# A change to a kernel

A Trainium2 kernel in Tile for eight cores. Each change is traced through the code before it is run; then its result is given, and at the end why.

## The inputs

From the reference program:

~~~python
kernel_name = 'mk_adaln_d1_jaxref_r4_11f3d8'
~~~

The reference program's inputs, by name, type and shape, before any split over the cores:

~~~text
L0_attn_hidden_states: bfloat16 [4, 1024, 512]
L0_attn_q_w: bfloat16 [512, 512]
L0_attn_q_b: bfloat16 [512]
L0_attn_k_w: bfloat16 [32, 512]
L0_attn_k_b: bfloat16 [32]
L0_attn_v_w: bfloat16 [32, 512]
L0_attn_v_b: bfloat16 [32]
L0_attn_o_w: bfloat16 [512, 512]
L0_attn_o_b: bfloat16 [512]
L0_ffn_SU_ug: bfloat16 [512]
L0_ffn_SU_dp: bfloat16 [2048]
L0_ffn_Wscale_ug: bfloat16 [4096]
L0_ffn_Wscale_dp: bfloat16 [512]
L0_ffn_W_up: bfloat16 [2048, 512]
L0_ffn_W_gate: bfloat16 [2048, 512]
L0_ffn_W_down: bfloat16 [512, 2048]
L0_c: bfloat16 [4, 512]
L0_wmod: bfloat16 [512, 3072]
~~~

## The kernel

This version passes the check below.

~~~python
import math
from contextlib import ExitStack
import ml_dtypes
import numpy as np
import concourse.bass as bass
from concourse import mybir
BF = mybir.dt.bfloat16
F32 = mybir.dt.float32
AF = mybir.ActivationFunctionType
OP = mybir.AluOpType
AX = mybir.AxisListType
def input_shard_spec():
    ab = ("core_a", "core_b")
    abh = ("core_a", "core_b", "hbm")
    return {
        "L0_attn_hidden_states": (ab, None, None),
        "L0_wmod": (None, abh),
        "L0_ffn_W_up": (abh, None),
        "L0_ffn_W_gate": (abh, None),
        "L0_ffn_W_down": (abh, None),
    }
def _had(n):
    h = np.array([[1.0]])
    while h.shape[0] < n:
        h = np.block([[h, h], [h, -h]])
    return h
def _consts():
    ident = np.eye(128)
    h128 = _had(128)
    a4 = np.zeros((128, 128))
    h4 = _had(4)
    for i in range(32):
        for c in range(4):
            for c2 in range(4):
                a4[i * 4 + c, c2 * 32 + i] = h4[c, c2]
    a16 = np.zeros((128, 128))
    h16 = _had(16)
    for d in range(8):
        for c in range(16):
            for c2 in range(16):
                a16[d * 16 + c, c2 * 8 + d] = h16[c, c2]
    k = np.arange(128)
    tri = (k[:, None] <= k[None, :]).astype(np.float64)
    return np.concatenate([ident, h128, a4, a16, tri], axis=1).astype(ml_dtypes.bfloat16)
def _flags():
    f = np.zeros((2, 128, 4))
    for p in range(2):
        for s in range(4):
            f[p, :, s] = 1.0 if (s % 2 == 1) == (p == 0) else 0.0
    return f.astype(ml_dtypes.bfloat16)
OWN = ([0, 3, 4, 7], [1, 2, 5, 6])
def kernel(tc, ins, outs):
    nc = tc.nc
    x_in = ins["L0_attn_hidden_states"]
    out = outs[0]
    pid = nc.partition_id()
    par = pid % 2
    cst_d = nc.inline_tensor(_consts(), name="cst_tab")
    flg_d = nc.inline_tensor(_flags(), name="flg_tab")
    with (
        ExitStack() as stack,
        tc.sbuf_pool(name="w", bufs=1) as P,
        tc.sbuf_pool(name="work", bufs=2) as W,
        tc.psum_pool(name="pS", bufs=2) as PS,
        tc.psum_pool(name="pA", bufs=1) as PA,
        tc.psum_pool(name="pM", bufs=3) as PM,
    ):
        def mm(name, dtype=F32, shape=None):
            return PM.tile(shape or [128, 512], dtype, name=name, tag="mm")
        cst = P.tile([128, 640], BF, name="cst")
        ident = cst[:, 0:128]
        h128 = cst[:, 128:256]
        a4 = cst[:, 256:384]
        a16 = cst[:, 384:512]
        tri = cst[:, 512:640]
        crow = P.tile([4, 512], BF, name="crow")
        wm = P.tile([128, 4, 384], BF, name="wm")
        xo = P.tile([128, 4, 512], BF, name="xo")
        xt = P.tile([128, 4, 512], BF, name="xt")
        kvw = P.tile([64, 512], BF, name="kvw")
        qw = P.tile([128, 4, 512], BF, name="qw", tag="t4")
        NR = 65
        rows = P.tile([NR, 128], BF, name="rows")
        vbr = P.tile([1, 32], BF, name="vbr")
        flg = P.tile([128, 4], BF, name="flg")
        raw = P.tile([128, 3, 8, 128], BF, name="raw", tag="t6")
        ow = P.tile([128, 4, 512], BF, name="ow")
        modx = P.tile([128, 8, 8], F32, name="modx")
        wug = [P.tile([128, 8, 2, 4, 128], BF, name=f"wug{h}") for h in range(2)]
        wdn = P.tile([128, 8, 16, 64], BF, name="wdn")
        gat = [P.tile([128, 8, 512], BF, name=f"gat{s}") for s in range(4)]
        cc = stack.enter_context(tc.collective(
            replica_groups=[list(range(8))],
            shared_outs=[modx[:], wug[0][:], wug[1][:], wdn[:]] + [g[:] for g in gat], sems=8))
        stack.enter_context(tc.manual_schedule(engines={
            mybir.EngineType.PE, mybir.EngineType.Activation, mybir.EngineType.DVE,
            mybir.EngineType.Pool, mybir.EngineType.SP}))
        ones = P.tile([128, 128], BF, name="ones")
        nc.vector.memset(ones[:], 1.0)
        warm = P.tile([128, 8], F32, name="warm")
        nc.scalar.activation(warm[:], ones[:, 0:8], AF.Tanh)
        mine_mod = P.tile([128, 8, 8], F32, name="mine_mod")
        nc.vector.memset(mine_mod[:], 0.0)
        vx = P.tile([128, 8, 33], BF, name="vx")
        vm = P.tile([128, 4, 33], BF, name="vm")
        nc.vector.memset(vx[:, :, 32:33], 1.0)
        mhalf = P.tile([128, 4], F32, name="mhalf")
        nc.vector.memset(mhalf[:], -0.5)
        own_t = [par, 3 - par, par + 4, 7 - par]
        oth_t = [1 - par, par + 2, 5 - par, par + 6]
        nc.sync.dma_start(out=crow[:], in_=ins["L0_c"][:, :])
        nc.sync.dma_start(out=cst[:], in_=cst_d[:, :])
        nc.sync.dma_start(out=wm[:], in_=ins["L0_wmod"].rearrange("(k p) n -> p k n", p=128))
        for s in range(4):
            nc.sync.dma_start(out=xo[:, s, :], in_=x_in[0, bass.ds(own_t[s] * 128, 128), :])
        nc.sync.dma_start(out=kvw[0:32, :], in_=ins["L0_attn_k_w"][:, :])
        nc.sync.dma_start(out=kvw[32:64, :], in_=ins["L0_attn_v_w"][:, :])
        nc.sync.dma_start(out=qw[:], in_=ins["L0_attn_q_w"].rearrange("(k p) n -> p k n", p=128))
        def raw_src(n):
            return ins[n][:, :].flatten().rearrange("(g q p) -> q g p", q=128, p=128)
        r0 = 0
        for n, k in (("L0_attn_q_b", 4), ("L0_ffn_SU_ug", 4), ("L0_ffn_SU_dp", 16), ("L0_attn_o_b", 4),
                     ("L0_ffn_Wscale_dp", 4), ("L0_ffn_Wscale_ug", 32)):
            q = nc.sync if k == 32 or n == "L0_ffn_SU_dp" else nc.gpsimd
            q.dma_start(out=rows[r0:r0 + k, :], in_=ins[n].rearrange("(c p) -> c p", p=128))
            r0 += k
        kb_row = ins["L0_attn_k_b"].rearrange("(o n) -> o n", o=1)
        nc.gpsimd.dma_start(out=rows[64:65, :].rearrange("o (g n) -> o g n", g=4),
                            in_=kb_row.unsqueeze(1).to_broadcast([1, 4, 32]))
        nc.sync.dma_start(out=vbr[:], in_=ins["L0_attn_v_b"].rearrange("(o n) -> o n", o=1))
        for s in range(4):
            nc.sync.dma_start(out=xt[:, s, :], in_=x_in[0, bass.ds(oth_t[s] * 128, 128), :])
        for h in range(2):
            for i, n in enumerate(("L0_ffn_W_up", "L0_ffn_W_gate")):
                nc.sync.dma_start(out=raw[:, i, 4 * h:4 * h + 4, :], in_=raw_src(n)[:, 4 * h:4 * h + 4, :])
        nc.sync.dma_start(out=raw[:, 2, :, :], in_=raw_src("L0_ffn_W_down"))
        nc.sync.dma_start(out=ow[:], in_=ins["L0_attn_o_w"].rearrange("(k p) n -> p k n", p=128))
        nc.sync.dma_start(out=flg[:], in_=flg_d[bass.ds(par, 1), :, :].rearrange("o p f -> p (o f)"))
        pcT = mm("pcT", BF, [128, 4, 4])
        for k in range(4):
            nc.tensor.transpose(pcT[:, k, :], crow[:, 128 * k:128 * k + 128], ident[0:4, 0:4])
        cth = P.tile([128, 4, 4], F32, name="cth")
        nc.scalar.activation(cth[:], pcT[:], AF.Tanh, scale=0.5)
        csT = P.tile([128, 4, 4, 2], BF, name="csT")
        nc.vector.scalar_tensor_tensor(csT[:], cth[:].unsqueeze(3).to_broadcast([128, 4, 4, 2]), 1.0,
                                       pcT[:].unsqueeze(3).to_broadcast([128, 4, 4, 2]), OP.add, OP.mult)
        pmod = mm("pmod", shape=[128, 3, 8])
        for j in range(3):
            for k in range(4):
                nc.tensor.matmul(pmod[:, j, :], wm[:, k, 128 * j:128 * j + 128], csT[:, k, :, :],
                                 start=(k == 0), stop=(k == 3))
        modc = P.tile([128, 24], F32, name="modc")
        SA, CA, GA, SB, CB, GB = (4 * v for v in range(6))
        class LN:
            def __init__(self, n):
                self.n = n
                self.mv = W.tile([128, 4, 2], F32, name="mv", bufs=3)
                self.rs = W.tile([128, 4], F32, name="rs", bufs=3)
                self.nm = W.tile([128, 4], F32, name="nm", bufs=3)
            def stat(self, i, src):
                st = W.tile([128, 6], F32, name="st", bufs=4)
                nc.vector.bn_stats(st[:], src)
                nc.vector.bn_aggr(self.mv[:, i, :], st[:])
            def root(self, a, b):
                ve = W.tile([128, 4], F32, name="ve", bufs=3)
                nc.vector.tensor_scalar(ve[:, a:b], self.mv[:, a:b, 1], 1e-5, 0.0, OP.add, OP.add)
                nc.gpsimd.tensor_tensor(out=self.rs[:, a:b], in0=ve[:, a:b], in1=mhalf[:, a:b], op=OP.pow)
            def neg(self, a, b):
                nc.vector.scalar_tensor_tensor(self.nm[:, a:b], self.mv[:, a:b, 0], -1.0, self.rs[:, a:b],
                                               OP.mult, OP.mult)
            def act(self, i, dst, src):
                nc.scalar.activation(dst, src, AF.Identity, bias=self.nm[:, i:i + 1], scale=self.rs[:, i:i + 1])
            def dve(self, i, dst, src):
                nc.vector.tensor_scalar(dst, src, self.mv[:, i, 0:1], self.rs[:, i:i + 1], OP.subtract, OP.mult)
        xn = P.tile([128, 8, 512], BF, name="xn", tag="t8a")
        hT = P.tile([128, 4, 1024], BF, name="hT", tag="t8b")
        lo, lt = LN(4), LN(4)
        lo.stat(0, xo[:, 0, :])
        nc.vector.tensor_scalar(mine_mod[:, :, 0:3], pmod[:].rearrange("p j s -> p s j"), 0.5, 0.0, OP.mult, OP.add)
        inc = cc.remote_dma_broadcast_einops(modx[:], mine_mod[:], remote_sem=cc.sems[0],
                                             rearrange="R p S f -> S p R f")
        cc.wait_inc(cc.sems[0], inc, acquire=[modx[:]])
        lo.stat(1, xo[:, 1, :])
        lo.root(0, 2)
        lo.stat(2, xo[:, 2, :])
        lo.stat(3, xo[:, 3, :])
        lo.root(2, 4)
        lo.dve(0, xn[:, 0, :], xo[:, 0, :])
        lo.dve(1, xn[:, 1, :], xo[:, 1, :])
        lo.dve(2, xn[:, 2, :], xo[:, 2, :])
        lo.dve(3, xn[:, 3, :], xo[:, 3, :])
        def heat(n):
            dum = mm("dum")
            for _ in range(n):
                nc.tensor.matmul(dum[:], ones[:], cst[:, 0:512], start=True, stop=True)
        qwT = P.tile([128, 4, 512], BF, name="qwT")
        kwT = P.tile([128, 4, 4, 32], BF, name="kwT")
        vwT = P.tile([128, 4, 32], BF, name="vwT")
        def qw_t(k):
            pt = mm("ptq", BF, [128, 1024])
            for o in range(4):
                nc.tensor.transpose(pt[:, 128 * o:128 * o + 128], qw[:, o, 128 * k:128 * k + 128], ident)
            nc.scalar.copy(qwT[:, k, :], pt[:, 0:512])
        heat(5)
        pk = mm("pk", BF, [128, 1024])
        for k in range(4):
            nc.tensor.transpose(pk[:, 64 * k:64 * k + 64], kvw[:, 128 * k:128 * k + 128], ident[0:64, 0:64])
        pkv = pk[:, 0:256].rearrange("p (k t f) -> p k t f", k=4, t=2)
        nc.scalar.copy(vwT[:], pkv[:, :, 1, :])
        nc.scalar.copy(kwT[:], pkv[:, :, 0, :].unsqueeze(2).to_broadcast([128, 4, 4, 32]))
        heat(3)
        for k in range(4):
            qw_t(k)
        prow = mm("prow", BF, [128, 1024])
        nc.tensor.transpose(prow[:, 0:NR], rows[:], ident[0:NR, 0:NR])
        cols = P.tile([128, NR], F32, name="cols")
        pvb = PA.tile([128, 32], F32, name="pvb", tag="pa")
        nc.tensor.matmul(pvb[:], ones[0:1, :], vbr[:], start=True, stop=True)
        vbb = P.tile([128, 32], F32, name="vbb")
        lt.stat(0, xt[:, 0, :])
        nc.vector.tensor_copy(out=cols[:], in_=prow[:, 0:NR])
        QB, SUG, SDP, OB, WSD, WSU, WSG, KB = 0, 4, 8, 24, 28, 32, 48, 64
        nc.vector.tensor_copy(out=vbb[:], in_=pvb[:])
        mine_dn = P.tile([128, 16, 64], BF, name="mine_dn")
        mine_ug = [P.tile([128, 2, 4, 128], BF, name=f"mine_ug{h}") for h in range(2)]
        def prep_ug(h):
            for i in range(2):
                p1 = mm("p1", shape=[128, 4, 128])
                for g in range(4):
                    nc.tensor.matmul(p1[:, g, :], raw[:, i, 4 * h + g, :], a4, start=True, stop=True)
                s1 = W.tile([128, 4, 4, 32], BF, name="s1")
                s1v, p1v = s1[:].rearrange("p c g i -> p g c i"), p1[:].rearrange("p g (c i) -> p g c i", c=4)
                if h == 0:
                    nc.scalar.copy(s1v, p1v)
                else:
                    nc.vector.tensor_copy(out=s1v, in_=p1v)
                yield
                p2 = mm("p2", shape=[128, 4, 128])
                nc.tensor.matmul(p2[:], h128, s1[:], start=True, stop=True)
                nc.vector.tensor_tensor(out=mine_ug[h][:, i, :, :], in0=p2[:],
                                        in1=sus[:, 0:4].unsqueeze(2).to_broadcast([128, 4, 128]), op=OP.mult)
                yield
            inc = cc.remote_dma_broadcast_einops(
                wug[h][:].rearrange("p r a c n -> p r (a c n)"), mine_ug[h][:].rearrange("p a c n -> p (a c n)"),
                remote_sem=cc.sems[1 + h], repeat="R p f -> S p R f")
            cc.wait_inc(cc.sems[1 + h], inc, acquire=[wug[h][:]])
            yield
        def prep_dn():
            for g4 in range(2):
                p1 = mm("p1", shape=[128, 4, 128])
                for g in range(4):
                    nc.tensor.matmul(p1[:, g, :], raw[:, 2, 4 * g4 + g, :], a16, start=True, stop=True)
                s1d = W.tile([128, 4, 128], BF, name="s1d")
                nc.vector.tensor_copy(out=s1d[:], in_=p1[:])
                yield
                p3 = mm("p3", shape=[128, 4, 16, 8])
                nc.tensor.matmul(p3[:], h128, s1d[:], start=True, stop=True)
                nc.vector.tensor_tensor(
                    out=mine_dn[:].rearrange("p c (g d) -> p g c d", d=8)[:, 4 * g4:4 * g4 + 4, :, :],
                    in0=p3[:],
                    in1=sus[:, 4:20].unsqueeze(1).unsqueeze(3).to_broadcast([128, 4, 16, 8]), op=OP.mult)
                yield
            inc = cc.remote_dma_broadcast_einops(
                wdn[:].rearrange("p r c n -> p r (c n)"), mine_dn[:].rearrange("p c n -> p (c n)"),
                remote_sem=cc.sems[3], repeat="R p f -> S p R f")
            cc.wait_inc(cc.sems[3], inc, acquire=[wdn[:]])
            yield
        qT = P.tile([128, 4, 512], BF, name="qT")
        kT = P.tile([128, 1024], BF, name="kT")
        def xn_t(half):
            pts = [PS.tile([128, 2, 512], BF, name="pth", tag="ps") for _ in range(2)]
            for s in range(4):
                for c in range(4):
                    nc.tensor.transpose(pts[c // 2][:, c % 2, 128 * s:128 * s + 128],
                                        xn[:, 4 * half + s, 128 * c:128 * c + 128], ident)
            return pts
        def h_evac(half, pts, act):
            for ch in range(4):
                dst, src = hT[:, ch, 512 * half:512 * half + 512], pts[ch // 2][:, ch % 2, :]
                if (ch < 2) == act:
                    if act:
                        nc.scalar.activation(dst, src, AF.Identity, bias=modc[:, SA + ch:SA + ch + 1],
                                             scale=modc[:, CA + ch:CA + ch + 1])
                    else:
                        nc.vector.tensor_scalar(dst, src, modc[:, CA + ch:CA + ch + 1],
                                                modc[:, SA + ch:SA + ch + 1], OP.mult, OP.add)
        def k_proj(half):
            pkk = PA.tile([128, 512], F32, name="pkk", tag="pa")
            for k in range(4):
                nc.tensor.matmul(pkk[:], kwT[:, k, :, :], hT[:, k, 512 * half:512 * half + 512],
                                 start=(k == 0), stop=(k == 3))
            yield
            nc.vector.tensor_scalar(kT[:, 512 * half:512 * half + 512], pkk[:], cols[:, KB:KB + 1], 0.0, OP.add, OP.add)
            yield
        def v_proj(half):
            pv = PA.tile([128, 4, 32], F32, name="pv", tag="pa")
            for s in range(4):
                for k in range(4):
                    t0 = 512 * half + 128 * s
                    nc.tensor.matmul(pv[:, s, :], hT[:, k, t0:t0 + 128], vwT[:, k, :], start=(k == 0), stop=(k == 3))
            nc.vector.tensor_tensor(out=vx[:, 4 * half:4 * half + 4, 0:32], in0=pv[:],
                                    in1=vbb[:].unsqueeze(1).to_broadcast([128, 4, 32]), op=OP.add)
        def q_proj(f):
            pq = mm("pq")
            for k in range(4):
                nc.tensor.matmul(pq[:], qwT[:, k, 128 * f:128 * f + 128], hT[:, k, 0:512],
                                 start=(k == 0), stop=(k == 3))
            nc.scalar.activation(qT[:, f, :], pq[:], AF.Identity, bias=cols[:, f:f + 1], scale=1.0)
        gates = P.tile([128, 2, 4], F32, name="gates")
        sgh = P.tile([128, 16], F32, name="sgh")
        wprod = P.tile([128, 16], F32, name="wprod")
        brow = P.tile([128, 2, 4], F32, name="brow")
        pt0 = xn_t(0)
        nc.vector.tensor_copy(out=modc[:].rearrange("p (r j) -> p r j", j=3), in_=modx[:, :, 0:3])
        for v in (CA, CB):
            nc.vector.tensor_scalar(modc[:, v:v + 4], modc[:, v:v + 4], 1.0, 0.0, OP.add, OP.add)
        h_evac(0, pt0, True)
        h_evac(0, pt0, False)
        sus = P.tile([128, 20], F32, name="sus")
        nc.vector.tensor_scalar(sus[:, 0:4], cols[:, SUG:SUG + 4], 1.0 / math.sqrt(512.0), 0.0, OP.mult, OP.add)
        nc.vector.tensor_scalar(sus[:, 4:20], cols[:, SDP:SDP + 16], 1.0 / math.sqrt(2048.0), 0.0, OP.mult, OP.add)
        G = nc.gpsimd
        for e, v in enumerate((GA, GB)):
            sg = W.tile([128, 4], F32, name="sg4")
            G.tensor_scalar(sg[:], modc[:, v:v + 4], 0.0, 0.0, OP.is_ge, OP.add)
            mg = W.tile([128, 4], F32, name="mg4")
            G.tensor_scalar(mg[:], modc[:, v:v + 4], 0.25, 0.0, OP.max, OP.add)
            ml = W.tile([128, 4], F32, name="ml4")
            G.tensor_scalar(ml[:], modc[:, v:v + 4], -0.25, 0.0, OP.min, OP.add)
            G.tensor_tensor(out=mg[:], in0=mg[:], in1=ml[:], op=OP.subtract)
            G.tensor_tensor(out=mg[:], in0=mg[:], in1=sg[:], op=OP.mult)
            G.tensor_tensor(out=gates[:, e, :], in0=mg[:], in1=ml[:], op=OP.add)
        G.tensor_tensor(out=brow[:, 0, :], in0=gates[:, 0, :], in1=cols[:, OB:OB + 4], op=OP.mult)
        G.tensor_tensor(out=brow[:, 1, :], in0=gates[:, 1, :], in1=cols[:, WSD:WSD + 4], op=OP.mult)
        gob = P.tile([128, 512], BF, name="gob")
        gb = P.tile([128, 512], F32, name="gb")
        woT = P.tile([128, 4, 512], BF, name="woT", tag="t4")
        xr = P.tile([128, 4, 512], BF, name="xr")
        def row_bcast(e, dst):
            dgs = []
            for o in range(4):
                dg = W.tile([128, 128], BF, name="dg", bufs=4)
                nc.gpsimd.tensor_scalar(dg[:], ident, brow[:, e, o:o + 1], 0.0, OP.mult, OP.add)
                dgs.append(dg)
            yield
            pb = mm("pb")
            for o in range(4):
                nc.tensor.matmul(pb[:, 128 * o:128 * o + 128], ones[:], dgs[o][:], start=True, stop=True)
            nc.vector.tensor_copy(out=dst[:], in_=pb[:])
            yield
        def xr_steps():
            for s in range(4):
                nc.gpsimd.tensor_tensor(out=xr[:, s, :], in0=xo[:, s, :], in1=gob[:], op=OP.add)
                yield
        def wo_steps():
            for o in range(4):
                nc.gpsimd.tensor_scalar(ow[:, o, :], ow[:, o, :], gates[:, 0, o:o + 1], 0.0, OP.mult, OP.add)
            yield
            for k in range(4):
                pt = mm("pto", BF, [128, 1024])
                for o in range(4):
                    nc.tensor.transpose(pt[:, 128 * o:128 * o + 128], ow[:, o, 128 * k:128 * k + 128], ident)
                nc.vector.tensor_copy(out=woT[:, k, :], in_=pt[:, 0:512])
                if k % 2:
                    yield
        ug1, pdn, wo, ro, rb, xrs = prep_ug(1), prep_dn(), wo_steps(), row_bcast(0, gob), row_bcast(1, gb), xr_steps()
        ug0 = prep_ug(0)
        next(ug0)
        kp = k_proj(0)
        next(kp)
        lt.stat(1, xt[:, 1, :])
        lt.stat(2, xt[:, 2, :])
        q_proj(0)
        next(kp)
        lt.stat(3, xt[:, 3, :])
        lt.root(0, 4)
        q_proj(1)
        lt.neg(0, 4)
        lt.dve(0, xn[:, 4, :], xt[:, 0, :])
        lt.dve(1, xn[:, 5, :], xt[:, 1, :])
        lt.act(2, xn[:, 6, :], xt[:, 2, :])
        lt.dve(3, xn[:, 7, :], xt[:, 3, :])
        next(ro)
        next(wo)
        next(ug0)
        q_proj(2)
        pt1 = xn_t(1)
        h_evac(1, pt1, True)
        h_evac(1, pt1, False)
        next(ug0)
        q_proj(3)
        v_proj(0)
        kp = k_proj(1)
        next(kp)
        next(kp)
        def kv_rest():
            v_proj(1)
            nc.gpsimd.tensor_tensor(out=vm[:], in0=vx[:, 4:8, :],
                                    in1=flg[:].unsqueeze(2).to_broadcast([128, 4, 33]), op=OP.mult)
            nc.vector.tensor_scalar(sgh[:], cols[:, WSG:WSG + 16], 0.5, 0.0, OP.mult, OP.add)
            nc.vector.tensor_tensor(out=wprod[:], in0=sgh[:], in1=cols[:, WSU:WSU + 16], op=OP.mult)
        scale = 1.0 / math.sqrt(32.0)
        t8a = P.tile([128, 2, 4, 512], BF, name="t8a", tag="t8a")
        attn = t8a[:, 0, :, :]
        xn2 = t8a[:, 1, :, :]
        x1 = P.tile([128, 4, 512], BF, name="x1", tag="t8b")
        units = []
        for s in range(4):
            for gp in range(2):
                blocks = [("o", s), ("t", s)] + [(w, j) for j in range(s) for w in ("o", "t")]
                for b, (kind, j) in enumerate(blocks):
                    units.append((s, gp, kind, j, b == 0, b == len(blocks) - 1))
        order = [0, 2, 1, 3] + list(range(4, len(units)))
        ps_of, pt_of, pa_of = {}, {}, {}
        def qk(i):
            s, gp, kind, j, first, last = units[i]
            ps = PS.tile([128, 2, 4, 128], F32, name="ps", tag="ps")
            kc = 128 * j + (512 if kind == "t" else 0)
            for u in range(2):
                r = 32 * (2 * gp + u)
                nc.tensor.matmul(ps[:, u, :, :], kT[r:r + 32, kc:kc + 128], qT[r:r + 32, :, 128 * s:128 * s + 128],
                                 start=True, stop=True)
            ps_of[i] = ps
        def ex(i):
            s, gp, kind, j, first, last = units[i]
            pT = W.tile([128, 8, 128], BF, name="pT", bufs=5)
            nc.scalar.activation(pT[:], ps_of.pop(i)[:].rearrange("p u f q -> p (u f) q"), AF.Exp, scale=scale)
            if kind == "o" and j == s:
                nc.gpsimd.affine_select(out=pT[:], in_=pT[:], pattern=[[0, 8], [1, 128]], compare_op=OP.is_ge,
                                        fill=0.0, base=0, channel_multiplier=-1)
            pt_of[i] = pT
        def av(i):
            s, gp, kind, j, first, last = units[i]
            if first:
                pa_of[0] = PA.tile([128, 8, 33], F32, name="pa", tag="pa")
            pa, pT = pa_of[0], pt_of.pop(i)
            v = vx[:, j, :] if kind == "o" else (vm[:, j, :] if j == s else vx[:, 4 + j, :])
            for e in range(8):
                nc.tensor.matmul(pa[:, e, :], pT[:, e, :], v, start=(first and e == 0), stop=(last and e == 7),
                                 skip_group_check=True)
            if last:
                rc = W.tile([128, 8, 1], F32, name="rc")
                nc.vector.reciprocal(rc[:], pa[:, :, 32:33])
                for u in range(2):
                    nc.vector.tensor_tensor(
                        out=attn[:, s, :].rearrange("p (f g d) -> p g f d", g=4, d=32)[:, 2 * gp + u],
                        in0=pa[:, 4 * u:4 * u + 4, 0:32],
                        in1=rc[:, 4 * u:4 * u + 4, :].to_broadcast([128, 4, 32]), op=OP.mult)
        h2Ta = P.tile([128, 2, 4, 256], BF, name="h2Ta")
        def o_steps(s):
            pt = mm("pta", BF, [128, 1024])
            for k in range(4):
                nc.tensor.transpose(pt[:, 128 * k:128 * k + 128], attn[:, s, 128 * k:128 * k + 128], ident)
            aT = W.tile([128, 4, 128], BF, name="aT")
            nc.vector.tensor_copy(out=aT[:].rearrange("p k q -> p (k q)"), in_=pt[:, 0:512])
            yield
            po = mm("po")
            for k in range(4):
                nc.tensor.matmul(po[:], aT[:, k, :], woT[:, k, :], start=(k == 0), stop=(k == 3))
            nc.vector.tensor_tensor(out=x1[:, s, :], in0=po[:], in1=xr[:, s, :], op=OP.add)
            l = LN(1)
            l.stat(0, x1[:, s, :])
            l.root(0, 1)
            yield
            l.dve(0, xn2[:, s, :], x1[:, s, :])
            yield
            pt = mm("pt2", BF, [128, 4, 128])
            for k in range(4):
                nc.tensor.transpose(pt[:, k, :], xn2[:, s, 128 * k:128 * k + 128], ident)
            for k in range(4):
                nc.vector.tensor_scalar(h2Ta[:, s // 2, k, 128 * (s % 2):128 * (s % 2) + 128], pt[:, k, :],
                                        modc[:, CB + k:CB + k + 1], modc[:, SB + k:SB + k + 1], OP.mult, OP.add)
            yield
        gTa = P.tile([128, 2, 16, 256], BF, name="gTa", tag="t16")
        def up_steps(half):
            for mi in range(16):
                r, hf = mi % 8, mi // 8
                m = 2 * r + hf
                pf = mm("pf", shape=[128, 2, 256])
                for a in (1, 0):
                    for k in range(4):
                        nc.tensor.matmul(pf[:, a, :], wug[hf][:, r, a, k, :], h2Ta[:, half, k, :],
                                         start=(k == 0), stop=(k == 3))
                    if a == 1:
                        yield
                th = W.tile([128, 256], F32, name="th", bufs=3)
                nc.scalar.activation(th[:], pf[:, 1, :], AF.Tanh, scale=sgh[:, m:m + 1])
                z = W.tile([128, 256], BF, name="z", bufs=3)
                nc.vector.scalar_tensor_tensor(z[:], th[:], 1.0, pf[:, 1, :], OP.add, OP.mult)
                nc.vector.scalar_tensor_tensor(gTa[:, half, m, :], pf[:, 0, :], wprod[:, m:m + 1], z[:],
                                               OP.mult, OP.mult)
                yield
        def down(s):
            pd = mm("pd")
            for c in range(16):
                nc.tensor.matmul(pd[:], gTa[:, s // 2, c, 128 * (s % 2):128 * (s % 2) + 128], wdn[:, :, c, :],
                                 start=(c == 0), stop=(c == 15))
            y = W.tile([128, 512], F32, name="y", bufs=1)
            nc.vector.tensor_tensor(out=y[:], in0=pd[:], in1=gb[:], op=OP.mult)
            fin = W.tile([128, 512], BF, name="fin", bufs=2)
            nc.vector.tensor_tensor(out=fin[:], in0=y[:], in1=x1[:, s, :], op=OP.add)
            inc = cc.remote_dma_broadcast_einops(gat[s][:], fin[:], remote_sem=cc.sems[4 + s],
                                                 repeat="R p f -> S p R f")
            cc.wait_inc(cc.sems[4 + s], inc, acquire=[gat[s][:]])
            for p in range(2):
                t = OWN[p][s]
                nc.sync.dma_start(
                    out=out[:, 128 * t:128 * t + 128, :].rearrange("b p d -> p b d"),
                    in_=gat[s][:].rearrange("q (b t) d -> q t b d", t=2)[:, p, :, :])
        osteps = [o_steps(s) for s in range(4)]
        ups = up_steps(0)
        o = osteps
        plan = {
            0: [ug0, ro], 1: [ug0], 2: [xrs], 3: [ug1], 4: [wo], 5: [ug1, xrs], 6: [wo], 7: [ug1, o[0]],
            9: [ug1, o[0], xrs], 10: [ug1], 11: [pdn, xrs], 12: [o[0]], 13: [o[0], pdn],
            15: [o[1], pdn], 16: [rb], 17: [o[1], pdn], 18: [rb, pdn], 19: [o[1]], 20: [o[1]],
            27: [o[2]], 29: [o[2]], 31: [o[2]], 32: [o[2]],
        }
        acc = 0.0
        n = len(units)
        LAG = 2
        qk(order[0])
        qk(order[1])
        ex(order[0])
        kv_rest()
        for i in range(n + LAG):
            if 0 < i and i + 1 < n:
                qk(order[i + 1])
            if 0 < i < n:
                ex(order[i])
            steps = plan.get(i, [])
            for g in steps:
                next(g, None)
            if i < 21 and len(steps) < 2:
                heat(1)
            if i >= 21:
                acc += 1.5
                while acc >= 1:
                    next(ups, None)
                    acc -= 1
            if i >= LAG:
                av(i - LAG)
        next(osteps[3])
        next(ups, None)
        next(ups, None)
        next(osteps[3])
        for _ in ups:
            pass
        next(osteps[3])
        down(0)
        next(osteps[3])
        down(1)
        for _ in up_steps(1):
            pass
        down(2)
        down(3)
~~~

## The check

Each version is built for the chip and then run in the instruction-level simulator with its race detector on. The run must end, and the outputs must be finite and agree with the reference within bounds. A version can fail by a data race, a semaphore race, a deadlock, NaN or inf, wrong values, a read of memory that it has not written, or a refusal by the build. The simulator fills memory that was never written with NaN and refuses most reads of bytes that still belong to an earlier tile. Tile gives a tile its slot at its first write; tiles of one tag take their slots in the order in which the code first writes them, while other ready work may be reordered; a deadlock over slots is found when the kernel is built.

## Change 1, to the kernel above

~~~diff
--- before.py
+++ after.py
@@ -110,9 +110,9 @@
         oth_t = [1 - par, par + 2, 5 - par, par + 6]
         nc.sync.dma_start(out=crow[:], in_=ins["L0_c"][:, :])
         nc.sync.dma_start(out=cst[:], in_=cst_d[:, :])
-        nc.sync.dma_start(out=wm[:], in_=ins["L0_wmod"].rearrange("(k p) n -> p k n", p=128))
         for s in range(4):
             nc.sync.dma_start(out=xo[:, s, :], in_=x_in[0, bass.ds(own_t[s] * 128, 128), :])
+        nc.sync.dma_start(out=wm[:], in_=ins["L0_wmod"].rearrange("(k p) n -> p k n", p=128))
         nc.sync.dma_start(out=kvw[0:32, :], in_=ins["L0_attn_k_w"][:, :])
         nc.sync.dma_start(out=kvw[32:64, :], in_=ins["L0_attn_v_w"][:, :])
         nc.sync.dma_start(out=qw[:], in_=ins["L0_attn_q_w"].rearrange("(k p) n -> p k n", p=128))
@@ -268,7 +268,8 @@
         qT = P.tile([128, 4, 512], BF, name="qT")
         kT = P.tile([128, 1024], BF, name="kT")
         def xn_t(half):
-            pts = [PS.tile([128, 2, 512], BF, name="pth", tag="ps") for _ in range(2)]
+            pts = [PS.tile([128, 2, 512], BF, name="pth", tag="ps") if half == 0 else mm("pth", BF, [128, 2, 512])
+                   for _ in range(2)]
             for s in range(4):
                 for c in range(4):
                     nc.tensor.transpose(pts[c // 2][:, c % 2, 128 * s:128 * s + 128],
@@ -277,7 +278,7 @@
         def h_evac(half, pts, act):
             for ch in range(4):
                 dst, src = hT[:, ch, 512 * half:512 * half + 512], pts[ch // 2][:, ch % 2, :]
-                if (ch < 2) == act:
+                if (ch < 2 - half) == act:
                     if act:
                         nc.scalar.activation(dst, src, AF.Identity, bias=modc[:, SA + ch:SA + ch + 1],
                                              scale=modc[:, CA + ch:CA + ch + 1])
@@ -361,39 +362,39 @@
                 for o in range(4):
                     nc.tensor.transpose(pt[:, 128 * o:128 * o + 128], ow[:, o, 128 * k:128 * k + 128], ident)
                 nc.vector.tensor_copy(out=woT[:, k, :], in_=pt[:, 0:512])
-                if k % 2:
-                    yield
+                yield
         ug1, pdn, wo, ro, rb, xrs = prep_ug(1), prep_dn(), wo_steps(), row_bcast(0, gob), row_bcast(1, gb), xr_steps()
         ug0 = prep_ug(0)
         next(ug0)
         kp = k_proj(0)
         next(kp)
         lt.stat(1, xt[:, 1, :])
+        lt.root(0, 2)
         lt.stat(2, xt[:, 2, :])
         q_proj(0)
         next(kp)
-        lt.stat(3, xt[:, 3, :])
-        lt.root(0, 4)
-        q_proj(1)
-        lt.neg(0, 4)
         lt.dve(0, xn[:, 4, :], xt[:, 0, :])
         lt.dve(1, xn[:, 5, :], xt[:, 1, :])
+        lt.stat(3, xt[:, 3, :])
+        lt.root(2, 4)
+        q_proj(1)
+        next(ug0)
+        lt.neg(2, 4)
         lt.act(2, xn[:, 6, :], xt[:, 2, :])
         lt.dve(3, xn[:, 7, :], xt[:, 3, :])
         next(ro)
         next(wo)
+        q_proj(2)
+        q_proj(3)
         next(ug0)
-        q_proj(2)
         pt1 = xn_t(1)
-        h_evac(1, pt1, True)
-        h_evac(1, pt1, False)
-        next(ug0)
-        q_proj(3)
         v_proj(0)
-        kp = k_proj(1)
-        next(kp)
-        next(kp)
         def kv_rest():
+            h_evac(1, pt1, True)
+            h_evac(1, pt1, False)
+            kp = k_proj(1)
+            next(kp)
+            next(kp)
             v_proj(1)
             nc.gpsimd.tensor_tensor(out=vm[:], in0=vx[:, 4:8, :],
                                     in1=flg[:].unsqueeze(2).to_broadcast([128, 4, 33]), op=OP.mult)
@@ -490,15 +491,18 @@
                 nc.vector.scalar_tensor_tensor(gTa[:, half, m, :], pf[:, 0, :], wprod[:, m:m + 1], z[:],
                                                OP.mult, OP.mult)
                 yield
+        def scale_dn():
+            for c in range(16):
+                nc.gpsimd.tensor_tensor(out=wdn[:, :, c, :], in0=wdn[:, :, c, :],
+                                        in1=gb[:].rearrange("p (r n) -> p r n", r=8), op=OP.mult)
+                yield
         def down(s):
             pd = mm("pd")
             for c in range(16):
                 nc.tensor.matmul(pd[:], gTa[:, s // 2, c, 128 * (s % 2):128 * (s % 2) + 128], wdn[:, :, c, :],
                                  start=(c == 0), stop=(c == 15))
-            y = W.tile([128, 512], F32, name="y", bufs=1)
-            nc.vector.tensor_tensor(out=y[:], in0=pd[:], in1=gb[:], op=OP.mult)
             fin = W.tile([128, 512], BF, name="fin", bufs=2)
-            nc.vector.tensor_tensor(out=fin[:], in0=y[:], in1=x1[:, s, :], op=OP.add)
+            nc.vector.tensor_tensor(out=fin[:], in0=pd[:], in1=x1[:, s, :], op=OP.add)
             inc = cc.remote_dma_broadcast_einops(gat[s][:], fin[:], remote_sem=cc.sems[4 + s],
                                                  repeat="R p f -> S p R f")
             cc.wait_inc(cc.sems[4 + s], inc, acquire=[gat[s][:]])
@@ -511,10 +515,10 @@
         ups = up_steps(0)
         o = osteps
         plan = {
-            0: [ug0, ro], 1: [ug0], 2: [xrs], 3: [ug1], 4: [wo], 5: [ug1, xrs], 6: [wo], 7: [ug1, o[0]],
-            9: [ug1, o[0], xrs], 10: [ug1], 11: [pdn, xrs], 12: [o[0]], 13: [o[0], pdn],
-            15: [o[1], pdn], 16: [rb], 17: [o[1], pdn], 18: [rb, pdn], 19: [o[1]], 20: [o[1]],
-            27: [o[2]], 29: [o[2]], 31: [o[2]], 32: [o[2]],
+            0: [ug0, ro], 1: [], 2: [xrs, ug1], 3: [wo], 4: [wo, ug1], 5: [wo, xrs], 6: [wo, ug1], 7: [o[0], xrs],
+            8: [ug1], 9: [o[0], ug1], 10: [xrs], 11: [pdn], 12: [o[0]], 13: [o[0], pdn],
+            14: [pdn], 15: [o[1]], 16: [pdn], 17: [o[1], pdn, rb], 18: [rb], 20: [o[1]], 21: [o[1]],
+            27: [o[2]], 29: [o[2]], 32: [o[2]], 33: [o[2]],
         }
         acc = 0.0
         n = len(units)
@@ -523,23 +527,27 @@
         qk(order[1])
         ex(order[0])
         kv_rest()
+        sg = scale_dn()
         for i in range(n + LAG):
             if 0 < i and i + 1 < n:
                 qk(order[i + 1])
             if 0 < i < n:
                 ex(order[i])
+            if i >= LAG:
+                av(i - LAG)
             steps = plan.get(i, [])
             for g in steps:
                 next(g, None)
-            if i < 21 and len(steps) < 2:
+            if i < 21 and not steps:
                 heat(1)
-            if i >= 21:
-                acc += 1.5
+            if i >= 22:
+                acc += 1.55
                 while acc >= 1:
                     next(ups, None)
                     acc -= 1
-            if i >= LAG:
-                av(i - LAG)
+                next(sg, None)
+        for _ in sg:
+            pass
         next(osteps[3])
         next(ups, None)
         next(ups, None)
~~~

### Trace

1. The diff, hunk by hunk.
 - The `wm` load moves behind the four `xo` loads on the sync queue.
 - `xn_t(1)` takes its two `pth` tiles from `mm` (PM, 3 slots) instead of tag `ps` (PS).
 - `h_evac` splits at `ch < 2 - half`.
 - `wo_steps` yields after every `k`.
 - The lead-in is reordered: `lt.root` in two halves, `next(ug0)`, `q_proj` and `v_proj(0)` moved, and `h_evac(1)` and `k_proj(1)` moved into `kv_rest`.
 - `scale_dn` is new. It multiplies `wdn` by `gb` on Pool, and `down` loses `y`.
 - `plan` is rewritten.
 - In the loop `av` moves ahead of the steps, `ups` starts at i = 22 and `sg` is driven.

2. The `wm` load: is it read early? Its reader is the `pmod` matmul, traced after all loads, and Tile derives the wait from the write of `wm`. Only arrival time changes. Closed.

3. `xn_t(1)` in PM. Each tile is [128, 2, 512] BF, 2 KiB, so one bank, and two of the three slots are held from `pt1 = xn_t(1)` until `h_evac(1, ...)`. Does anything written between them ask for more than the one free slot? The lines between are `v_proj(0)` (tag `pa`), `qk(order[0])` and `qk(order[1])` (tag `ps`) and `ex`. None uses `mm`. The four transposes per tile row read `xn` slabs 4 to 7, written by `lt.dve` and `lt.act` earlier. Closed by the opening lines of `kv_rest`, which free both slots.

4. `h_evac(1)` splits channels. With `act=True`, `(ch < 1) == True` gives ch 0. With `act=False`, `(ch < 1) == False` gives ch 1, 2, 3. All four are written once. For half 0 the split stays 0, 1 against 2, 3. Closed.

5. The LN halves: `lt.root(0, 2)` follows `lt.stat(0)` and `lt.stat(1)`, `lt.dve(0)` and `lt.dve(1)` need only `mv` and `rs`, and `lt.root(2, 4)` follows stats 2 and 3. `lt.neg(2, 4)` covers index 2, the only one `lt.act` reads. Closed.

6. `kv_rest` order: `qk(0)` and `qk(2)` are both kind "o", j = 0, so they read `kT[.., 0:128]`, from `k_proj(0)`. The first "t" unit is `qk(order[2])`, at i = 1, after `kv_rest` has run `k_proj(1)` to its second `next`. `qT` for all four `f` is written before, since `q_proj(0..3)` precede. `vx` slabs 0 to 3 come from `v_proj(0)`, 4 to 7 and `vm` from `kv_rest`. PA has one slot, and `pv`, `pkk`, `pv` are each read out before the next. Closed.

7. Each generator is counted against its yields, since a generator stopped short leaves work out.
 - `wo`: 1 + 4 = 5 yields; one `next` in the lead-in plus i = 3, 4, 5, 6. Complete before `o[0]`'s second step at i = 9 reads `woT`.
 - `ro`: lead-in and i = 0, complete, so `gob` exists before `xrs` at i = 2.
 - `xrs`: i = 2, 5, 7, 10, four of four.
 - `ug1`: i = 2, 4, 6, 8, 9, five of five.
 - `pdn`: i = 11, 13, 14, 16, 17, five of five.
 - `rb`: i = 17, 18, two of two.
 - `o[0]`: 7, 9, 12, 13; `o[1]`: 15, 17, 20, 21; `o[2]`: 27, 29, 32, 33. Four each; `o[3]` keeps its four in the tail.

8. `ug0` is left. `prep_ug` yields after `s1` and after `mine_ug` for i = 0, the same for i = 1, then once after the broadcast. That is five resumptions, and the fifth carries `cc.remote_dma_broadcast_einops(wug[h][:]...)` and `cc.wait_inc(cc.sems[1 + h], inc, acquire=[wug[h][:]])`. Before the change the calls were: after `ug0 = prep_ug(0)`, after `next(wo)`, after `h_evac(1, pt1, False)`, then `0: [ug0, ro]` and `1: [ug0]`. Five.

9. After the change: the first after `ug0 = prep_ug(0)`; the second after `q_proj(1)` (added); the third after `q_proj(3)`, which is the kept context line; the old one after `h_evac(1, pt1, False)` is removed. The plan has `0: [ug0, ro], 1: []`. Total four. The stops are: `s1` for i = 0, `mine_ug[0][:, 0]`, `s1` for i = 1, `mine_ug[0][:, 1]`. Is there a later call, such as a drain loop? The tail drains `sg`, `ups`, `osteps[3]` and `up_steps(1)`; `ug0` appears nowhere else. The generator stays suspended ahead of its broadcast.

10. Consequence: every core runs this code, so no core sends its piece into anyone's `wug[0]`, and `cc.sems[1]` is neither incremented nor waited on. No hang follows, because the wait is left out together with the send. Who else writes `wug[0]`? It is only named in the `P.tile` list, in `shared_outs`, in `prep_ug` and in `up_steps`. There is no memset and no DMA into it.

11. The first reader: `up_steps(0)` starts at i = 22, with `mi = 0`, `r, hf = 0, 0`, and `nc.tensor.matmul(pf[:, a, :], wug[hf][:, r, a, k, :], h2Ta[...])` with a = 1, k = 0. It loads `wug[0][:, 0, 1, 0, :]`, 128 columns that nothing wrote. For `mi` 0 to 7 all reads hit `wug[0]`; from `mi = 8` they hit `wug[1]`, which did arrive. So the first up matmul reads never-written memory, NaN in the simulator, on every schedule.

12. `scale_dn`: `wdn[:, :, c, :]` is [128, 8, 64] and `gb` viewed "(r n)" is [128, 8, 64], with the same column order as `pd` under `rhs = wdn[:, :, c, :]`. Both operands are SBUF, legal on Pool; the Trainium skill's PSUM page bars that engine only from PSUM. `sg` runs at i = 22 to 41, twenty trips for sixteen slices. `gb` is complete at i = 18 and `wdn` acquired at i = 17. `fin` reads one PSUM tensor and one SBUF tensor. Closed.

13. `av` before the steps: unit 3 ends s = 0 at i = 5, unit 11 ends s = 1 at i = 13, unit 23 ends s = 2 at i = 25; the `o` steps start at 7, 15 and 27. `h2Ta[:, 0]` is complete at i = 21, ahead of i = 22. Closed.

14. Ranking: the only fault found is the missing fifth `next(ug0)`. It is certain on every schedule, and it shows as a matmul reading `wug[0]` that was never filled. NaN in outputs would be the later face of the same fault, and a build refusal of the unwritten shared tile is the less likely alternative. The forecast is a read of memory that was never written.

Verdict before the run: it reads memory that it has not written, or goes out of bounds (chance of passing: 3 in 100).

### Result

The version read memory that it had not written, or went out of bounds.

~~~text
concourse.bass_interp.WorkerFailure: Worker process crashed during simulation: 1 (exit code 1), 2 (exit code 1), 3 (exit code 1), 4 (exit code 1), 5 (exit code 1), 6 (exit code 1), 7 (exit code 1), 8 (exit code 1)
Worker 1 raised RuntimeError: Attempt to read data for sbuf tensor wug0_129 (id: 19) accessed memory that's uninitialized
(The other workers' errors are in this exception's `raised`, and on stderr.)
~~~

## Trying a fix

Steps 9 to 11 found this fault. The tensor wug0_129 of the message is `wug[0]`, whose broadcast lies behind the missing fifth resumption of `ug0`. All eight workers fail, as step 10 expects from code that every core runs. The repair restores that resumption at i = 1.

~~~diff
--- before.py
+++ after.py
@@ -516,5 +516,5 @@
         o = osteps
         plan = {
-            0: [ug0, ro], 1: [], 2: [xrs, ug1], 3: [wo], 4: [wo, ug1], 5: [wo, xrs], 6: [wo, ug1], 7: [o[0], xrs],
+            0: [ug0, ro], 1: [ug0], 2: [xrs, ug1], 3: [wo], 4: [wo, ug1], 5: [wo, xrs], 6: [wo, ug1], 7: [o[0], xrs],
             8: [ug1], 9: [o[0], ug1], 10: [xrs], 11: [pdn], 12: [o[0]], 13: [o[0], pdn],
             14: [pdn], 15: [o[1]], 16: [pdn], 17: [o[1], pdn, rb], 18: [rb], 20: [o[1]], 21: [o[1]],
~~~

The fifth `next(ug0)` runs after both halves of `mine_ug[0]` are written and long before the up matmuls at i = 22, so `wug[0]` is sent and acquired. It takes no PSUM slot, and i = 1 merely loses one `heat(1)`. The remaining risk is a fault hidden so far in the later part, chiefly the extra BF rounding of `wdn` in `scale_dn`; the other counts close, so a pass is likely. Chance of passing: 91 in 100.

The patched version passed the check.

The check found no second fault behind the missing resumption; the run was in the simulator, not on a chip. The patch cures the fault: all cores now send their piece and `wug[0]` is acquired before the up matmuls. It gives up only the `heat(1)` of i = 1, and every hunk of the change stays. By the code another place would do, such as `3: [wo, ug0]` in the plan (not run).

## Why change 1 failed

A generator's code past a `yield` runs, and is traced, only when another `next` asks for it. That is Python's rule, and Tile can only order what was traced. Before the change the plan entry `1: [ug0]` supplied the last resumption. A chip would be harmed: by the code, the up and gate matmuls for `mi` 0 to 7 would multiply whatever bytes lay there (not run).

The trace in hindsight. The forecast was right. Steps 8 to 11 decided it and hold. The result settles the doubt between an uninitialized read and the NaN or build refusal weighed in step 14.

To carry over. When a change moves `next` calls of a generator between a lead-in and a step table, count the calls against the yields, and check that the stretch after the last work yield, here the broadcast and its wait, is still reached.
